# Attention score and running-max path of the graph-attention layers rebuilt on stacked buffers, with the row group size changed

A Trainium2 kernel in raw Bass, reviewed for correctness before it was run.

## The reference

~~~python
import numpy as np
import jax
import jax.numpy as jnp
def _softmax(x, axis=-1):
    return jax.nn.softmax(x, axis=axis)
def _gelu(x):
    return jax.nn.gelu(x, approximate=True)
def _silu(x):
    return jax.nn.silu(x)
def _sigmoid(x):
    return jax.nn.sigmoid(x)
def _layernorm(x, axis=-1, eps=1e-05):
    m = jnp.mean(x, axis=axis, keepdims=True)
    v = jnp.var(x, axis=axis, keepdims=True)
    return (x - m) / jnp.sqrt(v + eps)
def _scatter_add(tgt, idx, src, axis=0):
    return tgt.at[idx].add(src)
def _segment_sum(src, seg, n):
    return jax.ops.segment_sum(src, seg, n)
kernel_name = 'mk_gnn_resnorm_d2_gnn_r8_173e5e'
def setup_inputs(seed: int=0):
    np.random.seed(seed)
    _w = jnp.asarray
    def _rec_inputs():
        import jax
        import jax.numpy as jnp
        _gk = jax.random.key(seed)
        x = -0.000202 + 1 * jax.random.normal(jax.random.fold_in(_gk, 1), (6250, 128), jnp.float32)
        src = jax.random.randint(jax.random.fold_in(_gk, 2), (200000,), 0, 6250, jnp.int32)
        dst = jnp.minimum((6250 * jax.random.uniform(jax.random.fold_in(_gk, 3), (200000,)) ** 2.0).astype(jnp.int32), 49999)
        _o = jnp.argsort(dst, stable=True)
        src = src[_o]
        dst = dst[_o]
        return (x, src, dst)
    x, src, dst = _rec_inputs()
    def _L0_gnn_setup():
        import jax, jax.numpy as jnp
        import numpy as np
        N_NODES = 6250
        N_EDGES = 100000
        D_IN = 128
        U = 128
        H = 128
        key = jax.random.key(seed)
        ks = jax.random.split(key, 8)
        s = lambda d: 1.0 / np.sqrt(d)
        x = jax.random.normal(ks[0], (N_NODES, D_IN), dtype=jnp.float32)
        edge_index = jax.random.randint(ks[1], (2, N_EDGES), 0, N_NODES, dtype=jnp.int64)
        W1 = jax.random.normal(ks[2], (D_IN, U), dtype=jnp.float32) * s(D_IN)
        b1 = jax.random.normal(ks[3], (U,), dtype=jnp.float32) * 0.01
        W2 = jax.random.normal(ks[4], (2 * U, H), dtype=jnp.float32) * s(2 * U)
        b2 = jax.random.normal(ks[5], (H,), dtype=jnp.float32) * 0.01
        W3 = jax.random.normal(ks[6], (H, H), dtype=jnp.float32) * s(H)
        b3 = jax.random.normal(ks[7], (H,), dtype=jnp.float32) * 0.01
        return {'x': x, 'edge_index': edge_index, 'W1': W1, 'b1': b1, 'W2': W2, 'b2': b2, 'W3': W3, 'b3': b3}
    _L0_gnn_all = _L0_gnn_setup()
    _L0_gnn_in = {k: v for k, v in _L0_gnn_all.items() if k in ('W1', 'b1', 'W2', 'b2', 'W3', 'b3')}
    del _L0_gnn_all
    def _L1_gnn_setup():
        import jax, jax.numpy as jnp
        import numpy as np
        NEG_SLOPE = 0.2
        def _gat_conv(x, W, att_src, att_dst, bias, src, dst, n_nodes):
            h = x @ W
            a_src = h @ att_src
            a_dst = h @ att_dst
            e = a_src[src] + a_dst[dst]
            e = jnp.where(e > 0, e, NEG_SLOPE * e)
            m = jax.ops.segment_max(e, dst, num_segments=n_nodes)
            ex = jnp.exp(e - m[dst])
            denom = jax.ops.segment_sum(ex, dst, num_segments=n_nodes)
            alpha = ex / denom[dst]
            msg = alpha[:, None] * h[src]
            out = jax.ops.segment_sum(msg, dst, num_segments=n_nodes)
            return out + bias
        key = jax.random.key(seed)
        ks = jax.random.split(key, 12)
        N, E, F_in, H, F_out = (6250, 100000, 128, 128, 128)
        def glorot(k, shape):
            lim = float(np.sqrt(6.0 / sum(shape))) if len(shape) > 1 else float(np.sqrt(6.0 / shape[0]))
            return jax.random.uniform(k, shape, jnp.float32, -lim, lim)
        return {'x': jax.random.normal(ks[0], (N, F_in), jnp.float32), 'edge_index': jax.random.randint(ks[1], (2, E), 0, N, jnp.int64), 'W1': glorot(ks[2], (F_in, H)), 'att_src1': glorot(ks[3], (H,)), 'att_dst1': glorot(ks[4], (H,)), 'b1': jnp.zeros((H,), jnp.float32), 'W2': glorot(ks[5], (H, F_out)), 'att_src2': glorot(ks[6], (F_out,)), 'att_dst2': glorot(ks[7], (F_out,)), 'b2': jnp.zeros((F_out,), jnp.float32)}
    _L1_gnn_all = _L1_gnn_setup()
    _L1_gnn_in = {k: v for k, v in _L1_gnn_all.items() if k in ('W1', 'att_src1', 'att_dst1', 'b1', 'W2', 'att_src2', 'att_dst2', 'b2')}
    del _L1_gnn_all
    return {'x': x, 'src': src, 'dst': dst, 'L0_gnn_W1': _L0_gnn_in['W1'], 'L0_gnn_b1': _L0_gnn_in['b1'], 'L0_gnn_W2': _L0_gnn_in['W2'], 'L0_gnn_b2': _L0_gnn_in['b2'], 'L0_gnn_W3': _L0_gnn_in['W3'], 'L0_gnn_b3': _L0_gnn_in['b3'], 'L1_gnn_W1': _L1_gnn_in['W1'], 'L1_gnn_att_src1': _L1_gnn_in['att_src1'], 'L1_gnn_att_dst1': _L1_gnn_in['att_dst1'], 'L1_gnn_b1': _L1_gnn_in['b1'], 'L1_gnn_W2': _L1_gnn_in['W2'], 'L1_gnn_att_src2': _L1_gnn_in['att_src2'], 'L1_gnn_att_dst2': _L1_gnn_in['att_dst2'], 'L1_gnn_b2': _L1_gnn_in['b2']}
def reference(x, src, dst, L0_gnn_W1, L0_gnn_b1, L0_gnn_W2, L0_gnn_b2, L0_gnn_W3, L0_gnn_b3, L1_gnn_W1, L1_gnn_att_src1, L1_gnn_att_dst1, L1_gnn_b1, L1_gnn_W2, L1_gnn_att_src2, L1_gnn_att_dst2, L1_gnn_b2):
    import jax
    import jax.numpy as jnp
    def _L0_gnn_ref(x, edge_index, W1, b1, W2, b2, W3, b3):
        import jax, jax.numpy as jnp
        import numpy as np
        N_NODES = 6250
        N_EDGES = 100000
        D_IN = 128
        U = 128
        H = 128
        h = x @ W1 + b1
        src = edge_index[0]
        dst = edge_index[1]
        h_i = h[dst]
        h_j = h[src]
        e = jnp.concatenate([h_i, h_j - h_i], axis=-1)
        m = jax.nn.relu(e @ W2 + b2)
        m = jax.nn.relu(m @ W3 + b3)
        out = jax.ops.segment_max(m, dst, num_segments=N_NODES)
        return jax.nn.relu(out)
    def _L1_gnn_ref(x, edge_index, W1, att_src1, att_dst1, b1, W2, att_src2, att_dst2, b2):
        import jax, jax.numpy as jnp
        import numpy as np
        NEG_SLOPE = 0.2
        def _gat_conv(x, W, att_src, att_dst, bias, src, dst, n_nodes):
            h = x @ W
            a_src = h @ att_src
            a_dst = h @ att_dst
            e = a_src[src] + a_dst[dst]
            e = jnp.where(e > 0, e, NEG_SLOPE * e)
            m = jax.ops.segment_max(e, dst, num_segments=n_nodes)
            ex = jnp.exp(e - m[dst])
            denom = jax.ops.segment_sum(ex, dst, num_segments=n_nodes)
            alpha = ex / denom[dst]
            msg = alpha[:, None] * h[src]
            out = jax.ops.segment_sum(msg, dst, num_segments=n_nodes)
            return out + bias
        n_nodes = x.shape[0]
        loops = jnp.arange(n_nodes, dtype=edge_index.dtype)
        src = jnp.concatenate([edge_index[0], loops])
        dst = jnp.concatenate([edge_index[1], loops])
        h = _gat_conv(x, W1, att_src1, att_dst1, b1, src, dst, n_nodes)
        h = jax.nn.relu(h)
        h = _gat_conv(h, W2, att_src2, att_dst2, b2, src, dst, n_nodes)
        return jax.nn.relu(h)
    edge_index = jnp.stack([src, dst])
    x = _layernorm(x + _L0_gnn_ref(x, edge_index, L0_gnn_W1, L0_gnn_b1, L0_gnn_W2, L0_gnn_b2, L0_gnn_W3, L0_gnn_b3), axis=-1)
    x = _layernorm(x + _L1_gnn_ref(x, edge_index, L1_gnn_W1, L1_gnn_att_src1, L1_gnn_att_dst1, L1_gnn_b1, L1_gnn_W2, L1_gnn_att_src2, L1_gnn_att_dst2, L1_gnn_b2), axis=-1)
    return x
_drawn_inputs = setup_inputs
def setup_inputs(seed=0):
    import zlib
    import numpy as np
    out = dict(_drawn_inputs(seed))
    spreads = {'L1_gnn_b1': (0.0, 0.1), 'L1_gnn_b2': (0.0, 0.1)}
    factors = {'L0_gnn_b1': 8.0,
     'L0_gnn_b2': 8.0,
     'L0_gnn_b3': 6.629,
     'L1_gnn_att_dst1': 8.0,
     'L1_gnn_att_src2': 5.759,
     'L1_gnn_att_dst2': 8.0}
    for name, (base, spread) in spreads.items():
        noise = np.random.default_rng([zlib.crc32(name.encode()), seed]).standard_normal(out[name].shape)
        drawn = base * np.exp(spread * noise) if base else spread * noise
        out[name] = jnp.asarray(drawn.astype(out[name].dtype))
    for name, factor in factors.items():
        out[name] = (out[name] * factor).astype(out[name].dtype)
    return out
~~~

## The kernel before

This version passed the check below.

Parts that the change does not touch are left out, as marked.

~~~python
from contextlib import ExitStack
import concourse.bass as bass
from concourse import mybir
from concourse.alu_op_type import AluOpType as ALU
F32 = mybir.dt.float32
I32 = mybir.dt.int32
BF16, I16 = mybir.dt.bfloat16, mybir.dt.int16
ACT = mybir.ActivationFunctionType
AX_X = mybir.AxisListType.X
P = 128
BIG = 1.0e30
SLOPE = 0.2
EPS = 1e-5
class Tally:
    def __init__(self, sem):
        self.sem, self.n = sem, 0
    def up(self, n=1):
        self.n += n
        return self.sem
def cut(total, size, small):
    at, groups = 0, []
    while at < total:
# ... lines 23 to 32 left out
def edge_network(nc, t, out):
    N, F = t["x"].shape
    L = t["src"].shape[1]
    NB = -(-N // P)
    NP = NB * P
    FULL, REST = N // P, N % P
    G, RING, AHEAD = 8, 6, 4
    G1, RING1, PIECE = 9, 3, 7
    PIECES = -(-NB // PIECE)
    W = F + 2
    batches = [(k, min(k + 7, NB)) for k in range(0, NB, 7)]
    B = len(batches)
    groups, groups1 = cut(L, G, 4), cut(L, G1, 5)
    NG, NG1 = len(groups), len(groups1)
    CB = -(-L // P)
    BL = CB * P
    WINDOWS = NP + P
    P_compact = nc.dram_tensor("P_compact", (WINDOWS, F), F32).ap()
    rank_rows = nc.dram_tensor("rank_rows", (2, P * BL), BF16).ap()
    first_ranks = nc.dram_tensor("first_ranks", (1, P * CB), I32).ap()
    Q_table = nc.dram_tensor("Q_table", (NP, F), F32).ap()
    H_table = nc.dram_tensor("H_table", (NP, W), F32).ap()
    run_max = nc.dram_tensor("run_max", (P * L, F), F32).ap()
    run_sum = nc.dram_tensor("run_sum", (P * L, W), F32).ap()
    bounds_table = nc.dram_tensor("bounds_table", (NP, 2), F32).ap()
    ad_edges = nc.dram_tensor("ad_edges", (P * L, 1), F32).ap()
    with ExitStack() as ctx:
        def sb(name, shape, dt=F32):
            return ctx.enter_context(nc.sbuf_tensor(name, shape, dt))
        def sem(name):
            return ctx.enter_context(nc.semaphore(name))
# ... lines 64 to 100 left out
        cf_i, cf_part = sb("cf_i", [P, CB], I32), sb("cf_part", [P, 2, CB], I32)
        cf_f = sb("cf_f", [P, 2, CB])
        hot_low = ring_a[:, 0:CB * P].rearrange("p (k e) -> p k e", e=P)
        hot_high = ring_a[:, CB * P:CB * (P + NB)].rearrange("p (k e) -> p k e", e=NB)
        s = {n: sb(n, [P, NB]) for n in (
            "cnt", "base", "cfle", "row_f", "ends", "starts", "empty", "negE", "s0", "s3",
            "rstd", "centre", "ad", "ad_end")}
        row_i, end_i, start_i, place_i = (sb(n, [P, NB], I32) for n in ("row_i", "end_i", "start_i", "place_i"))
        zero_wide = sb("zero_wide", [P, L // 3])
        zero_tile = zero_wide[:, 0:W]
        assert L % 3 == 0
        r = {n: sb("r_" + n, [P, P]) for n in ("dfirst", "dlast", "link", "adl", "rs", "ma", "ms", "l", "cc")}
        state, state_shift = sb("state", [P, P]), sb("state_shift", [P, 3, P])
        fix, fix_s, fix_i = sb("fix", [P, W]), sb("fix_s", [P, 5]), sb("fix_i", [P, 1], I32)
        first_start_i, first_bounds = sb("first_start_i", [P, 1], I32), sb("first_bounds", [P, 2])
        bounds_sb, fix_f = sb("bounds_sb", [P, NB, 2]), sb("fix_f", [P, 3])
        two = sb("two", [P, 2, NB])
        stats, moments = sb("stats", [P, NB, 6]), sb("moments", [P, NB, 2])
        dcol = sb("dcol", [P, 2])
        gz, gd, gw = (sb(n, [P, G1]) for n in ("gz", "gd", "gw"))
        gmm = sb("gmm", [P, 2, G1 + 1])
        ge, gc = sb("ge", [P, 2, G1]), sb("gc", [P, 2, G1])
        ad_first = sb("ad_first", [P, 1])
        ps = [ctx.enter_context(nc.psum_tensor(f"ps{i}", [P, 512], F32)) for i in range(8)]
        blocks_ps = ps[2][:, :].bitcast(BF16)[:, 0:PIECE * P].rearrange("p (k e) -> p k e", e=P)
        dst_rows = ring_a[:, :].bitcast(I32)[:, 0:NP].rearrange("p (k e) -> p k e", e=P)
        below = ring_a[:, 0:NP].rearrange("p (k e) -> p k e", e=P)
        p_stage, q_stage = nodes(tab_flat, F), nodes(ring_b, F)
# ... lines 129 to 142 left out
        NQ = len(quads)
# ... lines 144 to 146 left out
        NPICK = len(by_product)
# ... lines 148 to 196 left out
        proj_turned, proj_copied, proj_made, proj_att, proj_tab = (
            sem(n) for n in ("proj_turned", "proj_copied", "proj_made", "proj_att", "proj_tab"))
        split_high, split_rest, split_mid, split_low = (
            sem(n) for n in ("split_high", "split_rest", "split_mid", "split_low"))
        coded, hot_made, picked, row_added, blocks_put = (
            sem(n) for n in ("coded", "hot_made", "picked", "row_added", "blocks_put"))
        scores_made, scores_exped, scaled, summed, mm_made = (
            sem(n) for n in ("scores_made", "scores_exped", "scaled", "summed", "mm_made"))
        skip_made, last_spread, carry_made, carry_exped, state_made, state_turned = (
            sem(n) for n in ("skip_made", "last_spread", "carry_made", "carry_exped", "state_made", "state_turned"))
        fix_scored, fix_exped, fix_made = sem("fix_scored"), sem("fix_exped"), sem("fix_made")
        end_scored, end_exped, end_weighed, own_scaled, out_summed = (
            sem(n) for n in ("end_scored", "end_exped", "end_weighed", "own_scaled", "out_summed"))
        def sync_program(sync):
# ... lines 211 to 237 left out
            def load_windows(g):
# ... lines 239 to 242 left out
                for j in range(j0, j1, 4):
# ... lines 244 to 246 left out
                    for i in range(n):
                        sync.dma_start(w_ring[:, slot, j + i - j0, :], P_compact[bass.ds(at[i], P), :]).then_inc(w_landed[slot], 16)
            sync.wait_ge(p_scattered, 16 * NB)
            sync.wait_ge(firsts_loaded, 16)
# ... lines 251 to 266 left out
            for layer in range(2):
                def load_src_row(g):
# ... lines 269 to 271 left out
                    j = groups1[g][1] - 1
                    sync.dma_start(src_row[:, at % 2, :], t["srcL"][j:j + 1, :].to_broadcast([P, P])).then_inc(row_landed[at % 2], 16)
                sync.wait_ge(ad_scattered, 16 * NB * (layer + 1))
                sync.dma_start(ad_exp[:, :], ad_edges.rearrange("(p l) a -> p (l a)", p=P)).then_inc(ad_loaded, 16)
                load_src_row(2)
                load_src_row(3)
                for g, (j0, j1) in enumerate(groups1):
                    if g + 4 in picks:
                        load_src_row(g + 4)
                    sync.wait_ge(summed, layer * L + j1)
                    sync.dma_start(run_sum.rearrange("(p l) f -> p l f", p=P)[:, j0:j1, :],
                                   r_ring[:, g % RING1, 0:j1 - j0, :]).then_inc(r_stored[g % RING1], 16)
                if layer == 0:
                    for b in range(B):
                        store_tables(B + b)
                else:
                    for b, (k0, k1) in enumerate(batches):
# ... lines 289 to 294 left out
        def pool_program(pool):
# ... lines 296 to 304 left out
            pool.iota(iota_col_i[:, :], pattern=[[0, 1]], base=0, channel_multiplier=1).then_inc(consts_made, 1)
            pool.iota(block_at_i[:, :], pattern=[[P, PIECE]], base=0, channel_multiplier=0).then_inc(consts_made, 1)
            pool.iota(next_i[:, :], pattern=[[P, NB]], base=1, channel_multiplier=1).then_inc(consts_made, 1)
            pool.memset(x_sb[:, NB - 1, :], 0.0).then_inc(blanks_made, 1)
# ... lines 309 to 332 left out
            for k in range(NB):
                pool.indirect_dma_start(
                    out=P_compact, out_offset=bass.IndirectOffsetOnAxis(ap=place_i[:, k:k + 1], axis=0),
                    in_=p_stage[:, k, :], in_offset=None, bounds_check=WINDOWS - 1, oob_is_err=False).then_inc(p_scattered, 16)
            pool.wait_ge(bounds_stored, 16)
            pool.wait_ge(dst_loaded, 16)
# ... lines 339 to 394 left out
        def scalar_program(scalar):
# ... lines 396 to 452 left out
            def store_max(g):
                j0, j1 = groups[g]
                scalar.wait_ge(evacuated, last_of[g] + 1)
                scalar.dma_start(run_max.rearrange("(c p) f -> p c f", p=P)[:, j0:j1, :],
                                 o_ring[:, g % RING, 0:j1 - j0, :]).then_inc(o_stored[g % RING], 16)
            scalar.wait_ge(ranks_stored, 32)
            scalar.wait_ge(p_scattered, 16 * NB)
# ... lines 460 to 470 left out
            def root(at, n):
                scalar.wait_ge(spread_made, n + 1)
                scalar.activation(s["rstd"][:, at], s["rstd"][:, at], ACT.Sqrt).then_inc(rooted, 1)
            def normalise(k0, k1, n):
                scalar.wait_ge(centred, n + 1)
                for k in range(k0, k1):
                    scalar.activation(x_sb[:, k, :], x_sb[:, k, :], ACT.Identity, bias=s["centre"][:, k:k + 1],
                                      scale=s["rstd"][:, k:k + 1]).then_inc(normed, 1)
            def project(pc, function):
                k0, k1 = batches[pc % B]
# ... lines 481 to 483 left out
                for q, (c0, n) in enumerate(triples7[pc % B]):
                    blk = ps[2 + q % 2][:, 0:n * W].rearrange("p (k f) -> p k f", f=W)
                    scalar.wait_ge(proj_att, 2 * (3 * pc + q + 1))
                    scalar.activation(tab[:, c0:c0 + n, 0:F], blk[:, :, 0:F], ACT.Copy).then_inc(proj_tab, 1)
                at, rest = slice(k0, k1), rest_space[:, 0:(k1 - k0) * W].rearrange("p (k f) -> p k f", f=W)
                scalar.wait_ge(proj_tab, 3 * pc + 3)
                scalar.activation(split[:, at, 0, :], tab[:, at, :], ACT.Copy).then_inc(split_high, 1)
                scalar.wait_ge(split_rest, pc + 1)
                scalar.activation(split[:, at, 1, :], rest, ACT.Copy).then_inc(split_mid, 1)
                scalar.wait_ge(split_low, pc + 1)
            scalar.wait_ge(scan_done, NQ)
# ... lines 495 to 501 left out
            for layer in range(2):
# ... lines 503 to 511 left out
                if layer:
                    scalar.wait_ge(out_summed, layer * B)
                code_of(2)
                for g, (j0, j1) in enumerate(groups1):
                    slot, n, par = g % RING1, j1 - j0, g % 2
                    scalar.wait_ge(scores_made, layer * NG1 + g + 1)
                    scalar.activation(ge[:, par, 0:n], ge[:, par, 0:n], ACT.Exp).then_inc(scores_exped, 1)
                    scalar.activation(gc[:, par, 0:n], gc[:, par, 0:n], ACT.Exp).then_inc(scores_exped, 1)
                    scalar.wait_ge(scores_exped, 2 * (layer * NG1 + g + 1))
                    for i in range(n):
                        scalar.activation(h_ring[:, slot, i, 0:F + 1], h_ring[:, slot, i, 0:F + 1], ACT.Copy,
                                          scale=ge[:, par, i:i + 1]).then_inc(scaled, 1)
                        if g + 3 in picks and i == G1 - 1:
                            code_of(g + 3)
                scalar.wait_ge(carry_made, layer + 1)
                scalar.activation(r["ma"][:, :], r["ma"][:, :], ACT.Exp).then_inc(carry_exped, 1)
                scalar.activation(r["cc"][:, :], r["cc"][:, :], ACT.Exp).then_inc(carry_exped, 1)
                scalar.wait_ge(fix_scored, layer + 1)
                scalar.activation(fix_s[:, 3:5], fix_s[:, 3:5], ACT.Exp).then_inc(fix_exped, 1)
                scalar.wait_ge(h_stored, 16 * B * (layer + 1))
                for b, (k0, k1) in enumerate(batches):
                    at, u = slice(k0, k1), layer * B + b
                    scalar.wait_ge(end_scored, u + 1)
                    scalar.activation(two[:, :, at], two[:, :, at], ACT.Exp).then_inc(end_exped, 1)
                    scalar.wait_ge(end_weighed, u + 1)
                    for k in range(k0, k1):
                        scalar.activation(tab[:, k, 0:F], tab[:, k, 0:F], ACT.Copy, scale=two[:, 1, k:k + 1]).then_inc(own_scaled, 1)
                    if layer == 0 and b >= 1:
                        project(B + b - 1, ACT.Relu)
# ... lines 541 to 550 left out
        def vector_program(vector):
            vector.wait_ge(consts_made, 8)
            vector.wait_ge(cf_loaded, 32)
            vector.tensor_copy(iota_row[:, :], iota_i[:, :]).then_inc(dve.up(), 1)
            vector.tensor_scalar(cf_part[:, 0, :], cf_i[:, :], P - 1, None, ALU.bitwise_and).then_inc(dve.up(), 1)
            vector.tensor_scalar(cf_part[:, 1, :], cf_i[:, :], 7, None, ALU.logical_shift_right).then_inc(dve.up(), 1)
            vector.wait_ge(dve.sem, dve.n)
            vector.tensor_copy(cf_f[:, :, :], cf_part[:, :, :]).then_inc(dve.up(), 1)
            vector.wait_ge(dve.sem, dve.n)
            vector.tensor_tensor(hot_high, iota_row[:, 0:NB].unsqueeze(1).to_broadcast([P, CB, NB]),
                                 cf_f[:, 1, :].unsqueeze(2).to_broadcast([P, CB, NB]), ALU.is_equal).then_inc(hist_hot, 1)
            vector.tensor_tensor(hot_low, iota_row[:, :].unsqueeze(1).to_broadcast([P, CB, P]),
                                 cf_f[:, 0, :].unsqueeze(2).to_broadcast([P, CB, P]), ALU.is_equal).then_inc(hist_hot, 1)
            vector.wait_ge(hist_done, 1)
            vector.tensor_copy(s["cnt"][:, :], ps[0][:, 0:NB]).then_inc(cnt_made, 1)
            def count_up(o, call):
# ... lines 567 to 570 left out
                vector.wait_ge(dve.sem, dve.n)
                vector.tensor_tensor(s["base"][:, :], s["base"][:, :], s["s0"][:, :], ALU.subtract).then_inc(dve.up(), 1)
                vector.wait_ge(dve.sem, dve.n)
                vector.tensor_tensor(o, ps[1][:, 0:NB], s["base"][:, :], ALU.add).then_inc(dve.up(), 1)
                vector.wait_ge(dve.sem, dve.n)
            count_up(s["cfle"][:, :], 1)
            vector.tensor_scalar(s["row_f"][:, :], s["cfle"][:, :], -1.0, 0.0, ALU.add, ALU.max).then_inc(dve.up(), 1)
            vector.wait_ge(dve.sem, dve.n)
            vector.tensor_copy(row_i[:, :], s["row_f"][:, :]).then_inc(rows_made, 1)
            vector.tensor_copy(next_n[:, :], next_i[:, :]).then_inc(dve.up(), 1)
            vector.tensor_copy(block_at[:, :, :], block_at_i[:, :].unsqueeze(2).to_broadcast([P, PIECE, P])).then_inc(dve.up(), 1)
            vector.tensor_copy(ident_b[:, :], ident[:, :]).then_inc(dve.up(), 1)
            for c in range(PIECES):
                vector.tensor_scalar(code_bias[:, c:c + 1], iota_col_i[:, :], -1.0, float(-c * PIECE * P), ALU.mult, ALU.add).then_inc(dve.up(), 1)
            vector.tensor_copy(iota_col[:, :], iota_col_i[:, :]).then_inc(dve.up(), 1)
            vector.wait_ge(dve.sem, dve.n)
            vector.wait_ge(w_loaded, 16 * 15)
            vector.tensor_tensor(weights["Wpq"][:, 0:F], weights["W2a"][:, :], weights["W2b"][:, :], ALU.subtract).then_inc(folded, 1)
            vector.tensor_copy(weights["Wpq"][:, F:2 * F], weights["W2b"][:, :]).then_inc(folded, 1)
            def count_rows(b):
# ... lines 591 to 700 left out
            def scan_quad(i):
# ... lines 702 to 709 left out
                vector.tensor_tensor_scan(
                    scanned[:, b, 0:n * P], b_ring[:, g % RING, 1, a * P:(a + n) * P], ps[2 + b][:, 0:n * P],
                    initial, ALU.add, ALU.max).then_inc(scan_done, 1)
            spread_ranks(0)
            for i in range(NQ + 1):
# ... lines 715 to 718 left out
            def spread_of(k0, k1):
# ... lines 720 to 724 left out
                vector.wait_ge(dve.sem, dve.n)
                vector.tensor_scalar(s["rstd"][:, k0:k1], moments[:, k0:k1, 1], EPS, None, ALU.add).then_inc(spread_made, 1)
            def centre(k0, k1, n):
                at = slice(k0, k1)
                vector.wait_ge(rooted, n + 1)
                vector.reciprocal(s["rstd"][:, at], s["rstd"][:, at]).then_inc(dve.up(), 1)
                vector.wait_ge(dve.sem, dve.n)
                vector.scalar_tensor_tensor(out=s["centre"][:, at], in0=moments[:, at, 0], scalar=-1.0,
                                            in1=s["rstd"][:, at], op0=ALU.mult, op1=ALU.mult).then_inc(centred, 1)
            def project(pc):
                k0, k1 = batches[pc % B]
                for q, (c0, n) in enumerate(triples7[pc % B]):
                    blk = ps[2 + q % 2][:, 0:n * W].rearrange("p (k f) -> p k f", f=W)
                    vector.wait_ge(proj_made, 3 * pc + q + 1)
                    vector.tensor_copy(tab[:, c0:c0 + n, F + 1], blk[:, :, F]).then_inc(proj_att, 1)
                    vector.tensor_copy(s["ad"][:, c0:c0 + n], blk[:, :, F + 1]).then_inc(proj_att, 1)
                at, rest = slice(k0, k1), rest_space[:, 0:(k1 - k0) * W].rearrange("p (k f) -> p k f", f=W)
                vector.wait_ge(split_high, pc + 1)
                vector.tensor_tensor(rest, tab[:, at, :], split[:, at, 0, :], ALU.subtract).then_inc(split_rest, 1)
                vector.wait_ge(split_mid, pc + 1)
                vector.tensor_tensor(split[:, at, 2, :], rest, split[:, at, 1, :], ALU.subtract).then_inc(split_low, 1)
            vector.wait_ge(scan_done, NQ)
            vector.memset(tab[:, :, F:F + 1], 1.0).then_inc(ones_made, 1)
            for b, (k0, k1) in enumerate(batches):
# ... lines 749 to 753 left out
                vector.scalar_tensor_tensor(out=x_sb[:, k0:k1, :], in0=E0[:, k0:k1, :], scalar=0.0,
                                            in1=x_sb[:, k0:k1, :], op0=ALU.max, op1=ALU.add).then_inc(dve.up(), 1)
                vector.wait_ge(dve.sem, dve.n)
                spread_of(k0, k1)
# ... lines 758 to 761 left out
            for layer in range(2):
                vector.wait_ge(ad_loaded, 16 * (layer + 1))
                vector.wait_ge(adx_loaded, 16 * (layer + 1))
                vector.wait_ge(proj_tab, 3 * B * (layer + 1))
                vector.wait_ge(proj_copied, 2 * B * (layer + 1))
                vector.wait_ge(proj_att, 6 * B * (layer + 1))
                own_all = two[:, 1, :]
                vector.tensor_tensor(own_all, tab[:, :, F + 1], s["ad"][:, :], ALU.add).then_inc(dve.up(), 1)
                vector.tensor_tensor(s["ad_end"][:, :], s["ad"][:, :], s["negE"][:, :], ALU.add).then_inc(dve.up(), 1)
                vector.wait_ge(dve.sem, dve.n)
                vector.scalar_tensor_tensor(out=own_all, in0=own_all, scalar=SLOPE, in1=own_all,
                                            op0=ALU.mult, op1=ALU.max).then_inc(dve.up(), 1)
                keep = ring_b[:, 0:L]
                vector.tensor_scalar(keep, neg[:, :], 0.0, None, ALU.is_ge).then_inc(dve.up(), 1)
                vector.tensor_copy(ad_exp[:, 0:1], ad_first[:, :]).then_inc(dve.up(), 1)
                vector.wait_ge(dve.sem, dve.n)
                vector.tensor_tensor_scan(ring_b[:, L:2 * L], keep, ad_exp[:, :], 0.0, ALU.mult, ALU.add).then_inc(dve.up(), 1)
                vector.wait_ge(dve.sem, dve.n)
                vector.tensor_copy(ad_exp[:, :], ring_b[:, L:2 * L]).then_inc(dve.up(), 1)
                vector.wait_ge(dve.sem, dve.n)
                def pick(g, c):
# ... lines 783 to 788 left out
                                         blocks_ps[:, 0:k1 - k0, :], ALU.is_equal).then_inc(hot_made, 1)
                def add_parts(g):
                    at = layer * NPICK + picks[g]
                    parts = ps[at % 2][:, 0:3 * W].rearrange("p (s f) -> p f s", s=3)
                    vector.wait_ge(picked, (at + 1) * PIECES)
                    vector.tensor_reduce(h_ring[:, g % RING1, G1 - 1, :], parts, AX_X, ALU.add).then_inc(row_added, 1)
                previous, prev_max = zero_tile[:, 0:F + 1], zero_tile[:, F + 1:W]
                vector.memset(gmm[:, 1, G1:G1 + 1], 0.0).then_inc(dve.up(), 1)
                vector.wait_ge(dve.sem, dve.n)
                vector.wait_ge(blocks_put, PIECE * (layer + 1))
                pn = G1
                for g, (j0, j1) in enumerate(groups1):
                    slot, n, par, gi = g % RING1, j1 - j0, g % 2, layer * NG1 + g
                    vector.wait_ge(h_landed[slot], h_value[gi])
                    if g in picks:
                        vector.wait_ge(row_added, layer * NPICK + picks[g] + 1)
                    if g >= RING1:
                        vector.wait_ge(r_stored[slot], r_value[gi - RING1])
                    a_src, top = h_ring[:, slot, 0:n, F + 1], r_ring[:, slot, 0:n, F + 1]
                    ngs, ads = neg[:, j0:j1], ad_exp[:, j0:j1]
                    mm = gmm[:, par, :]
                    vector.tensor_tensor_scan(top, ngs, a_src, prev_max, ALU.add, ALU.max).then_inc(dve.up(), 1)
                    vector.tensor_tensor(gz[:, 0:n], a_src, ads, ALU.add).then_inc(dve.up(), 1)
                    vector.wait_ge(dve.sem, dve.n - 1)
                    vector.tensor_tensor(gd[:, 0:n], top, ads, ALU.add).then_inc(dve.up(), 1)
                    vector.tensor_copy(mm[:, 0:1], gmm[:, 1 - par, pn:pn + 1]).then_inc(dve.up(), 1)
                    vector.wait_ge(dve.sem, dve.n - 1)
                    vector.scalar_tensor_tensor(out=mm[:, 1:n + 1], in0=gd[:, 0:n], scalar=SLOPE, in1=gd[:, 0:n],
                                                op0=ALU.mult, op1=ALU.max).then_inc(dve.up(), 1)
                    vector.scalar_tensor_tensor(out=gw[:, 0:n], in0=gz[:, 0:n], scalar=SLOPE, in1=gz[:, 0:n],
                                                op0=ALU.mult, op1=ALU.max).then_inc(dve.up(), 1)
                    vector.wait_ge(dve.sem, dve.n)
                    if g >= 2:
                        vector.wait_ge(scaled, layer * L + groups1[g - 2][1])
                    vector.tensor_tensor(ge[:, par, 0:n], gw[:, 0:n], mm[:, 1:n + 1], ALU.subtract).then_inc(dve.up(), 1)
                    vector.tensor_tensor(gz[:, 0:n], mm[:, 0:n], mm[:, 1:n + 1], ALU.subtract).then_inc(dve.up(), 1)
                    vector.wait_ge(dve.sem, dve.n)
                    vector.tensor_tensor(gc[:, par, 0:n], gz[:, 0:n], ngs, ALU.add).then_inc(scores_made, 1)
                    if g + 2 in picks:
                        pick(g + 2, 0)
                    vector.wait_ge(scores_exped, 2 * (gi + 1))
                    for i in range(n):
                        vector.wait_ge(scaled, layer * L + j0 + i + 1)
                        vector.scalar_tensor_tensor(
                            out=r_ring[:, slot, i, 0:F + 1], in0=previous, scalar=gc[:, par, i:i + 1],
                            in1=h_ring[:, slot, i, 0:F + 1], op0=ALU.mult, op1=ALU.add).then_inc(summed, 1)
                        previous = r_ring[:, slot, i, 0:F + 1]
                        if g + 2 in picks and i + 1 < PIECES:
                            pick(g + 2, i + 1)
                        vector.wait_ge(summed, layer * L + j0 + i + 1)
                        if g + 1 in picks and i == G1 - 1:
                            add_parts(g + 1)
                    prev_max = r_ring[:, slot, n - 1, F + 1:W]
                    pn = n
                vector.memset(fix[:, :], 0.0).then_inc(skip_made, 1)
                vector.wait_ge(last_spread, 4 * (layer + 1))
                vector.tensor_copy(r["adl"][:, :], ps[6][:, 0:P]).then_inc(dve.up(), 1)
                vector.tensor_tensor_scan(r["rs"][:, :], r["link"][:, :], ps[5][:, 0:P], -BIG, ALU.add, ALU.max).then_inc(dve.up(), 1)
                vector.memset(r["cc"][:, :], 0.0).then_inc(dve.up(), 1)
                vector.wait_ge(dve.sem, dve.n)
                vector.tensor_tensor(r["ma"][:, :], ps[5][:, 0:P], r["adl"][:, :], ALU.add).then_inc(dve.up(), 1)
                vector.tensor_tensor(r["ms"][:, :], r["rs"][:, :], r["adl"][:, :], ALU.add).then_inc(dve.up(), 1)
                vector.wait_ge(dve.sem, dve.n)
                vector.scalar_tensor_tensor(out=r["ma"][:, :], in0=r["ma"][:, :], scalar=SLOPE, in1=r["ma"][:, :],
                                            op0=ALU.mult, op1=ALU.max).then_inc(dve.up(), 1)
                vector.scalar_tensor_tensor(out=r["ms"][:, :], in0=r["ms"][:, :], scalar=SLOPE, in1=r["ms"][:, :],
                                            op0=ALU.mult, op1=ALU.max).then_inc(dve.up(), 1)
                vector.wait_ge(dve.sem, dve.n)
                vector.tensor_tensor(r["ma"][:, :], r["ma"][:, :], r["ms"][:, :], ALU.subtract).then_inc(dve.up(), 1)
                vector.tensor_tensor(r["cc"][:, 1:P], r["ms"][:, 0:P - 1], r["ms"][:, 1:P], ALU.subtract).then_inc(dve.up(), 1)
                vector.wait_ge(dve.sem, dve.n)
                vector.tensor_tensor(r["cc"][:, :], r["cc"][:, :], r["link"][:, :], ALU.add).then_inc(carry_made, 1)
                vector.wait_ge(carry_exped, 2 * (layer + 1))
                vector.tensor_tensor(r["l"][:, :], ps[7][:, 0:P], r["ma"][:, :], ALU.mult).then_inc(dve.up(), 1)
                vector.wait_ge(dve.sem, dve.n)
                vector.tensor_tensor(r["ma"][:, :], ps[4][:, 0:P], r["ma"][:, :], ALU.mult).then_inc(dve.up(), 1)
                vector.memset(state_shift[:, :, :], 0.0).then_inc(dve.up(), 1)
                vector.wait_ge(dve.sem, dve.n)
                vector.tensor_tensor_scan(state[:, :], r["cc"][:, :], r["ma"][:, :], 0.0, ALU.mult, ALU.add).then_inc(dve.up(), 1)
                vector.wait_ge(dve.sem, dve.n)
                vector.tensor_copy(state_shift[:, 0, 1:P], state[:, 0:P - 1]).then_inc(state_made, 1)
                vector.wait_ge(state_made, 3 * layer + 1)
                vector.tensor_tensor_scan(state[:, :], r["cc"][:, :], r["l"][:, :], 0.0, ALU.mult, ALU.add).then_inc(dve.up(), 1)
                vector.wait_ge(dve.sem, dve.n)
                vector.tensor_copy(state_shift[:, 1, 1:P], state[:, 0:P - 1]).then_inc(state_made, 1)
                vector.tensor_copy(state_shift[:, 2, 1:P], r["rs"][:, 0:P - 1]).then_inc(state_made, 1)
                vector.wait_ge(state_turned, 3 * (layer + 1))
                vector.wait_ge(fix_loaded, 16 * (layer + 1))
                ad_f = ad_first[:, 0:1]
                sc = fix_s
                vector.tensor_copy(sc[:, 0:1], fix[:, F + 1:W]).then_inc(dve.up(), 1)
                vector.tensor_copy(sc[:, 1:2], ps[6][:, 0:1]).then_inc(dve.up(), 1)
                vector.wait_ge(dve.sem, dve.n)
                vector.tensor_tensor(sc[:, 2:3], sc[:, 0:1], sc[:, 1:2], ALU.max).then_inc(dve.up(), 1)
                vector.wait_ge(dve.sem, dve.n)
                vector.tensor_copy(fix[:, F + 1:W], sc[:, 2:3]).then_inc(dve.up(), 1)
                vector.wait_ge(dve.sem, dve.n)
                vector.tensor_scalar(sc[:, 0:3], sc[:, 0:3], ad_f, None, ALU.add).then_inc(dve.up(), 1)
                vector.wait_ge(dve.sem, dve.n)
                vector.scalar_tensor_tensor(out=sc[:, 0:3], in0=sc[:, 0:3], scalar=SLOPE, in1=sc[:, 0:3],
                                            op0=ALU.mult, op1=ALU.max).then_inc(dve.up(), 1)
                vector.wait_ge(dve.sem, dve.n)
                vector.tensor_scalar(sc[:, 3:5], sc[:, 0:2], sc[:, 2:3], None, ALU.subtract).then_inc(fix_scored, 1)
                vector.wait_ge(fix_exped, layer + 1)
                vector.tensor_scalar(fix[:, 0:F + 1], fix[:, 0:F + 1], sc[:, 3:4], None, ALU.mult).then_inc(fix_made, 1)
                vector.wait_ge(fix_made, 3 * layer + 1)
                vector.scalar_tensor_tensor(out=fix[:, 0:F], in0=ps[4][:, 0:F], scalar=sc[:, 4:5], in1=fix[:, 0:F],
                                            op0=ALU.mult, op1=ALU.add).then_inc(fix_made, 1)
                vector.scalar_tensor_tensor(out=fix[:, F:F + 1], in0=ps[5][:, 0:1], scalar=sc[:, 4:5], in1=fix[:, F:F + 1],
                                            op0=ALU.mult, op1=ALU.add).then_inc(fix_made, 1)
                name = "c1" if layer == 0 else "c2"
                for b, (k0, k1) in enumerate(batches):
                    at, n, u = slice(k0, k1), k1 - k0, layer * B + b
                    end_score, own_score, top, both = two[:, 0, at], two[:, 1, at], s["s0"][:, at], two[:, :, at]
                    vector.wait_ge(node_rows[b], node_value(b, 3 + layer))
                    vector.tensor_tensor(end_score, E1[:, at, F + 1], s["ad_end"][:, at], ALU.add).then_inc(dve.up(), 1)
                    vector.wait_ge(dve.sem, dve.n)
                    vector.scalar_tensor_tensor(out=end_score, in0=end_score, scalar=SLOPE, in1=end_score,
                                                op0=ALU.mult, op1=ALU.max).then_inc(dve.up(), 1)
                    vector.wait_ge(dve.sem, dve.n)
                    vector.tensor_tensor(top, end_score, own_score, ALU.max).then_inc(dve.up(), 1)
                    vector.wait_ge(dve.sem, dve.n)
                    vector.tensor_tensor(both, both, top.unsqueeze(1).to_broadcast([P, 2, n]), ALU.subtract).then_inc(end_scored, 1)
                    vector.wait_ge(end_exped, u + 1)
                    vector.tensor_tensor(s["s3"][:, at], E1[:, at, F], end_score, ALU.mult).then_inc(dve.up(), 1)
                    vector.wait_ge(dve.sem, dve.n)
                    vector.tensor_tensor(s["s3"][:, at], s["s3"][:, at], own_score, ALU.add).then_inc(dve.up(), 1)
                    vector.wait_ge(dve.sem, dve.n)
                    vector.reciprocal(s["s3"][:, at], s["s3"][:, at]).then_inc(dve.up(), 1)
                    vector.wait_ge(dve.sem, dve.n)
                    vector.tensor_tensor(both, both, s["s3"][:, at].unsqueeze(1).to_broadcast([P, 2, n]), ALU.mult).then_inc(end_weighed, 1)
                    vector.wait_ge(end_weighed, u + 1)
                    for k in range(k0, k1):
# ... lines 922 to 927 left out
                    vector.tensor_tensor(E1[:, at, 0:F], E1[:, at, 0:F],
                                         bias[name][:, :].unsqueeze(1).to_broadcast([P, n, F]), ALU.add).then_inc(out_summed, 1)
                    if layer == 0:
                        if b >= 1:
# ... lines 932 to 934 left out
                    vector.scalar_tensor_tensor(out=x_sb[:, at, :], in0=E1[:, at, 0:F], scalar=0.0,
                                                in1=x_sb[:, at, :], op0=ALU.max, op1=ALU.add).then_inc(dve.up(), 1)
                    vector.wait_ge(dve.sem, dve.n)
                    spread_of(k0, k1)
# ... lines 939 to 943 left out
        def tensor_program(tensor):
# ... lines 945 to 1062 left out
            for layer in range(2):
# ... lines 1064 to 1078 left out
                for g in by_product:
                    for c in range(PIECES):
                        pick(g, c)
                slot, n = (NG1 - 1) % RING1, groups1[-1][1] - groups1[-1][0]
                whole_last = r_ring[:, slot, n - 1, :]
                tensor.wait_ge(summed, (layer + 1) * L)
                tensor.transpose(ps[4][:, 0:P], whole_last[:, 0:F], ident[:, :]).then_inc(last_spread, 1)
                spread(whole_last[:, F + 1:W], ps[5][:, 0:P]).then_inc(last_spread, 1)
                spread(ad_exp[:, L - 1:L], ps[6][:, 0:P]).then_inc(last_spread, 1)
                spread(whole_last[:, F:F + 1], ps[7][:, 0:P]).then_inc(last_spread, 1)
                tensor.wait_ge(state_made, 3 * (layer + 1))
                for i in range(3):
                    tensor.transpose(ps[4 + i][:, 0:P], state_shift[:, i, :], ident[:, :]).then_inc(state_turned, 1)
                if layer == 0:
                    for b in range(B):
# ... lines 1094 to 1100 left out
_NAMES = {"x": "x", "srcT": "src", "src": "src", "srcL": "src", "dst": "dst", "W1": "L0_gnn_W1", "b1": "L0_gnn_b1", "W2": "L0_gnn_W2",
# ... lines 1102 to 1104 left out
def kernel(**inputs):
# ... lines 1106 to 1108 left out
    N, F = inputs["x"].shape
    E = inputs["src"].shape[0]
    L = -(-E // 128)
    nc = bacc.Bacc("TRN2", target_bir_lowering=False, num_devices=1)
    arrays, aps = {}, {}
    for short, name in _NAMES.items():
# ... lines 1115 to 1122 left out
        aps[short] = nc.dram_tensor(f"in_{short}", a.shape, mybir.dt.from_np(a.dtype), kind="ExternalInput").ap()
    out = nc.dram_tensor("out", (N, F), F32, kind="ExternalOutput").ap()
# ... lines 1125 to 1128 left out
~~~

## The change

The running maximum of each segment is now taken over the full score, source term plus destination term. The destination term therefore no longer has to be added again for the carries between partitions, the boundary fix and the node ends. Raw scores and maxima sit in one double-buffered tile `gz`, so a single leaky step, a single subtract and a single Exp serve both the edge weights and the carry weights. The scalar engine copies the maxima into the last column of `r_ring`, announced by `tops_put`, which relieves the vector engine. Groups shrink from nine rows to eight.

~~~diff
--- before.py
+++ after.py
@@ -36,9 +36,9 @@
     NB = -(-N // P)
     NP = NB * P
     FULL, REST = N // P, N % P
     G, RING, AHEAD = 8, 6, 4
-    G1, RING1, PIECE = 9, 3, 7
+    G1, RING1, PIECE = 8, 3, 7
     PIECES = -(-NB // PIECE)
     W = F + 2
     batches = [(k, min(k + 7, NB)) for k in range(0, NB, 7)]
     B = len(batches)
@@ -103,24 +103,24 @@
         hot_low = ring_a[:, 0:CB * P].rearrange("p (k e) -> p k e", e=P)
         hot_high = ring_a[:, CB * P:CB * (P + NB)].rearrange("p (k e) -> p k e", e=NB)
         s = {n: sb(n, [P, NB]) for n in (
             "cnt", "base", "cfle", "row_f", "ends", "starts", "empty", "negE", "s0", "s3",
-            "rstd", "centre", "ad", "ad_end")}
+            "rstd", "centre", "ad")}
         row_i, end_i, start_i, place_i = (sb(n, [P, NB], I32) for n in ("row_i", "end_i", "start_i", "place_i"))
         zero_wide = sb("zero_wide", [P, L // 3])
         zero_tile = zero_wide[:, 0:W]
         assert L % 3 == 0
-        r = {n: sb("r_" + n, [P, P]) for n in ("dfirst", "dlast", "link", "adl", "rs", "ma", "ms", "l", "cc")}
+        r = {n: sb("r_" + n, [P, P]) for n in ("dfirst", "dlast", "link", "rs", "ma", "ms", "l", "cc")}
         state, state_shift = sb("state", [P, P]), sb("state_shift", [P, 3, P])
         fix, fix_s, fix_i = sb("fix", [P, W]), sb("fix_s", [P, 5]), sb("fix_i", [P, 1], I32)
         first_start_i, first_bounds = sb("first_start_i", [P, 1], I32), sb("first_bounds", [P, 2])
         bounds_sb, fix_f = sb("bounds_sb", [P, NB, 2]), sb("fix_f", [P, 3])
         two = sb("two", [P, 2, NB])
         stats, moments = sb("stats", [P, NB, 6]), sb("moments", [P, NB, 2])
         dcol = sb("dcol", [P, 2])
-        gz, gd, gw = (sb(n, [P, G1]) for n in ("gz", "gd", "gw"))
-        gmm = sb("gmm", [P, 2, G1 + 1])
-        ge, gc = sb("ge", [P, 2, G1]), sb("gc", [P, 2, G1])
+        gz, gl = sb("gz", [P, 2, 2, G1 + 1]), sb("gl", [P, 2, G1 + 1])
+        gl_pairs = gl[:, :, :].rearrange("p r c -> p (r c)")[:, 1:1 + 2 * G1].rearrange("p (r c) -> p r c", c=G1)
+        gw = sb("gw", [P, 2, 2, G1])
         ad_first = sb("ad_first", [P, 1])
         ps = [ctx.enter_context(nc.psum_tensor(f"ps{i}", [P, 512], F32)) for i in range(8)]
         blocks_ps = ps[2][:, :].bitcast(BF16)[:, 0:PIECE * P].rearrange("p (k e) -> p k e", e=P)
         dst_rows = ring_a[:, :].bitcast(I32)[:, 0:NP].rearrange("p (k e) -> p k e", e=P)
@@ -199,10 +199,10 @@
         split_high, split_rest, split_mid, split_low = (
             sem(n) for n in ("split_high", "split_rest", "split_mid", "split_low"))
         coded, hot_made, picked, row_added, blocks_put = (
             sem(n) for n in ("coded", "hot_made", "picked", "row_added", "blocks_put"))
-        scores_made, scores_exped, scaled, summed, mm_made = (
-            sem(n) for n in ("scores_made", "scores_exped", "scaled", "summed", "mm_made"))
+        scores_made, scores_exped, scaled, summed, tops_put = (
+            sem(n) for n in ("scores_made", "scores_exped", "scaled", "summed", "tops_put"))
         skip_made, last_spread, carry_made, carry_exped, state_made, state_turned = (
             sem(n) for n in ("skip_made", "last_spread", "carry_made", "carry_exped", "state_made", "state_turned"))
         fix_scored, fix_exped, fix_made = sem("fix_scored"), sem("fix_exped"), sem("fix_made")
         end_scored, end_exped, end_weighed, own_scaled, out_summed = (
@@ -278,8 +278,9 @@
                 for g, (j0, j1) in enumerate(groups1):
                     if g + 4 in picks:
                         load_src_row(g + 4)
                     sync.wait_ge(summed, layer * L + j1)
+                    sync.wait_ge(tops_put, layer * NG1 + g + 1)
                     sync.dma_start(run_sum.rearrange("(p l) f -> p l f", p=P)[:, j0:j1, :],
                                    r_ring[:, g % RING1, 0:j1 - j0, :]).then_inc(r_stored[g % RING1], 16)
                 if layer == 0:
                     for b in range(B):
@@ -514,14 +515,16 @@
                 code_of(2)
                 for g, (j0, j1) in enumerate(groups1):
                     slot, n, par = g % RING1, j1 - j0, g % 2
                     scalar.wait_ge(scores_made, layer * NG1 + g + 1)
-                    scalar.activation(ge[:, par, 0:n], ge[:, par, 0:n], ACT.Exp).then_inc(scores_exped, 1)
-                    scalar.activation(gc[:, par, 0:n], gc[:, par, 0:n], ACT.Exp).then_inc(scores_exped, 1)
-                    scalar.wait_ge(scores_exped, 2 * (layer * NG1 + g + 1))
+                    scalar.activation(gw[:, par, :, 0:n], gw[:, par, :, 0:n], ACT.Exp).then_inc(scores_exped, 1)
+                    if g >= RING1:
+                        scalar.wait_ge(r_stored[slot], r_value[layer * NG1 + g - RING1])
+                    scalar.activation(r_ring[:, slot, 0:n, F + 1], gz[:, par, 1, 1:n + 1], ACT.Copy).then_inc(tops_put, 1)
+                    scalar.wait_ge(scores_exped, layer * NG1 + g + 1)
                     for i in range(n):
                         scalar.activation(h_ring[:, slot, i, 0:F + 1], h_ring[:, slot, i, 0:F + 1], ACT.Copy,
-                                          scale=ge[:, par, i:i + 1]).then_inc(scaled, 1)
+                                          scale=gw[:, par, 0, i:i + 1]).then_inc(scaled, 1)
                         if g + 3 in picks and i == G1 - 1:
                             code_of(g + 3)
                 scalar.wait_ge(carry_made, layer + 1)
                 scalar.activation(r["ma"][:, :], r["ma"][:, :], ACT.Exp).then_inc(carry_exped, 1)
@@ -766,9 +769,8 @@
                 vector.wait_ge(proj_copied, 2 * B * (layer + 1))
                 vector.wait_ge(proj_att, 6 * B * (layer + 1))
                 own_all = two[:, 1, :]
                 vector.tensor_tensor(own_all, tab[:, :, F + 1], s["ad"][:, :], ALU.add).then_inc(dve.up(), 1)
-                vector.tensor_tensor(s["ad_end"][:, :], s["ad"][:, :], s["negE"][:, :], ALU.add).then_inc(dve.up(), 1)
                 vector.wait_ge(dve.sem, dve.n)
                 vector.scalar_tensor_tensor(out=own_all, in0=own_all, scalar=SLOPE, in1=own_all,
                                             op0=ALU.mult, op1=ALU.max).then_inc(dve.up(), 1)
                 keep = ring_b[:, 0:L]
@@ -791,10 +793,10 @@
                     at = layer * NPICK + picks[g]
                     parts = ps[at % 2][:, 0:3 * W].rearrange("p (s f) -> p f s", s=3)
                     vector.wait_ge(picked, (at + 1) * PIECES)
                     vector.tensor_reduce(h_ring[:, g % RING1, G1 - 1, :], parts, AX_X, ALU.add).then_inc(row_added, 1)
-                previous, prev_max = zero_tile[:, 0:F + 1], zero_tile[:, F + 1:W]
-                vector.memset(gmm[:, 1, G1:G1 + 1], 0.0).then_inc(dve.up(), 1)
+                previous = zero_tile[:, 0:F + 1]
+                vector.memset(gz[:, :, :, :], 0.0).then_inc(dve.up(), 1)
                 vector.wait_ge(dve.sem, dve.n)
                 vector.wait_ge(blocks_put, PIECE * (layer + 1))
                 pn = G1
                 for g, (j0, j1) in enumerate(groups1):
@@ -803,56 +805,51 @@
                     if g in picks:
                         vector.wait_ge(row_added, layer * NPICK + picks[g] + 1)
                     if g >= RING1:
                         vector.wait_ge(r_stored[slot], r_value[gi - RING1])
-                    a_src, top = h_ring[:, slot, 0:n, F + 1], r_ring[:, slot, 0:n, F + 1]
-                    ngs, ads = neg[:, j0:j1], ad_exp[:, j0:j1]
-                    mm = gmm[:, par, :]
-                    vector.tensor_tensor_scan(top, ngs, a_src, prev_max, ALU.add, ALU.max).then_inc(dve.up(), 1)
-                    vector.tensor_tensor(gz[:, 0:n], a_src, ads, ALU.add).then_inc(dve.up(), 1)
+                    a_src, ngs, ads = h_ring[:, slot, 0:n, F + 1], neg[:, j0:j1], ad_exp[:, j0:j1]
+                    z, last = gz[:, par, :, :], gz[:, 1 - par, 1, pn:pn + 1]
+                    if g >= 2:
+                        vector.wait_ge(tops_put, gi - 1)
+                    vector.tensor_tensor(z[:, 0, 1:n + 1], a_src, ads, ALU.add).then_inc(dve.up(), 1)
+                    vector.tensor_copy(z[:, 1, 0:1], last).then_inc(dve.up(), 1)
                     vector.wait_ge(dve.sem, dve.n - 1)
-                    vector.tensor_tensor(gd[:, 0:n], top, ads, ALU.add).then_inc(dve.up(), 1)
-                    vector.tensor_copy(mm[:, 0:1], gmm[:, 1 - par, pn:pn + 1]).then_inc(dve.up(), 1)
-                    vector.wait_ge(dve.sem, dve.n - 1)
-                    vector.scalar_tensor_tensor(out=mm[:, 1:n + 1], in0=gd[:, 0:n], scalar=SLOPE, in1=gd[:, 0:n],
-                                                op0=ALU.mult, op1=ALU.max).then_inc(dve.up(), 1)
-                    vector.scalar_tensor_tensor(out=gw[:, 0:n], in0=gz[:, 0:n], scalar=SLOPE, in1=gz[:, 0:n],
+                    vector.tensor_tensor_scan(z[:, 1, 1:n + 1], ngs, z[:, 0, 1:n + 1], last, ALU.add, ALU.max).then_inc(dve.up(), 1)
+                    vector.wait_ge(dve.sem, dve.n)
+                    vector.scalar_tensor_tensor(out=gl[:, :, 0:n + 1], in0=z[:, :, 0:n + 1], scalar=SLOPE, in1=z[:, :, 0:n + 1],
                                                 op0=ALU.mult, op1=ALU.max).then_inc(dve.up(), 1)
                     vector.wait_ge(dve.sem, dve.n)
                     if g >= 2:
                         vector.wait_ge(scaled, layer * L + groups1[g - 2][1])
-                    vector.tensor_tensor(ge[:, par, 0:n], gw[:, 0:n], mm[:, 1:n + 1], ALU.subtract).then_inc(dve.up(), 1)
-                    vector.tensor_tensor(gz[:, 0:n], mm[:, 0:n], mm[:, 1:n + 1], ALU.subtract).then_inc(dve.up(), 1)
+                    vector.tensor_tensor(gw[:, par, :, 0:n], gl_pairs[:, :, 0:n],
+                                         gl[:, 1:2, 1:n + 1].to_broadcast([P, 2, n]), ALU.subtract).then_inc(dve.up(), 1)
                     vector.wait_ge(dve.sem, dve.n)
-                    vector.tensor_tensor(gc[:, par, 0:n], gz[:, 0:n], ngs, ALU.add).then_inc(scores_made, 1)
+                    vector.tensor_tensor(gw[:, par, 1, 0:n], gw[:, par, 1, 0:n], ngs, ALU.add).then_inc(scores_made, 1)
                     if g + 2 in picks:
                         pick(g + 2, 0)
-                    vector.wait_ge(scores_exped, 2 * (gi + 1))
+                    vector.wait_ge(scores_exped, gi + 1)
                     for i in range(n):
                         vector.wait_ge(scaled, layer * L + j0 + i + 1)
                         vector.scalar_tensor_tensor(
-                            out=r_ring[:, slot, i, 0:F + 1], in0=previous, scalar=gc[:, par, i:i + 1],
+                            out=r_ring[:, slot, i, 0:F + 1], in0=previous, scalar=gw[:, par, 1, i:i + 1],
                             in1=h_ring[:, slot, i, 0:F + 1], op0=ALU.mult, op1=ALU.add).then_inc(summed, 1)
                         previous = r_ring[:, slot, i, 0:F + 1]
                         if g + 2 in picks and i + 1 < PIECES:
                             pick(g + 2, i + 1)
                         vector.wait_ge(summed, layer * L + j0 + i + 1)
                         if g + 1 in picks and i == G1 - 1:
                             add_parts(g + 1)
-                    prev_max = r_ring[:, slot, n - 1, F + 1:W]
                     pn = n
                 vector.memset(fix[:, :], 0.0).then_inc(skip_made, 1)
-                vector.wait_ge(last_spread, 4 * (layer + 1))
-                vector.tensor_copy(r["adl"][:, :], ps[6][:, 0:P]).then_inc(dve.up(), 1)
+                vector.wait_ge(last_spread, 3 * (layer + 1))
                 vector.tensor_tensor_scan(r["rs"][:, :], r["link"][:, :], ps[5][:, 0:P], -BIG, ALU.add, ALU.max).then_inc(dve.up(), 1)
                 vector.memset(r["cc"][:, :], 0.0).then_inc(dve.up(), 1)
                 vector.wait_ge(dve.sem, dve.n)
-                vector.tensor_tensor(r["ma"][:, :], ps[5][:, 0:P], r["adl"][:, :], ALU.add).then_inc(dve.up(), 1)
-                vector.tensor_tensor(r["ms"][:, :], r["rs"][:, :], r["adl"][:, :], ALU.add).then_inc(dve.up(), 1)
+                vector.tensor_copy(r["ma"][:, :], ps[5][:, 0:P]).then_inc(dve.up(), 1)
                 vector.wait_ge(dve.sem, dve.n)
                 vector.scalar_tensor_tensor(out=r["ma"][:, :], in0=r["ma"][:, :], scalar=SLOPE, in1=r["ma"][:, :],
                                             op0=ALU.mult, op1=ALU.max).then_inc(dve.up(), 1)
-                vector.scalar_tensor_tensor(out=r["ms"][:, :], in0=r["ms"][:, :], scalar=SLOPE, in1=r["ms"][:, :],
+                vector.scalar_tensor_tensor(out=r["ms"][:, :], in0=r["rs"][:, :], scalar=SLOPE, in1=r["rs"][:, :],
                                             op0=ALU.mult, op1=ALU.max).then_inc(dve.up(), 1)
                 vector.wait_ge(dve.sem, dve.n)
                 vector.tensor_tensor(r["ma"][:, :], r["ma"][:, :], r["ms"][:, :], ALU.subtract).then_inc(dve.up(), 1)
                 vector.tensor_tensor(r["cc"][:, 1:P], r["ms"][:, 0:P - 1], r["ms"][:, 1:P], ALU.subtract).then_inc(dve.up(), 1)
@@ -873,18 +870,15 @@
                 vector.tensor_copy(state_shift[:, 1, 1:P], state[:, 0:P - 1]).then_inc(state_made, 1)
                 vector.tensor_copy(state_shift[:, 2, 1:P], r["rs"][:, 0:P - 1]).then_inc(state_made, 1)
                 vector.wait_ge(state_turned, 3 * (layer + 1))
                 vector.wait_ge(fix_loaded, 16 * (layer + 1))
-                ad_f = ad_first[:, 0:1]
                 sc = fix_s
                 vector.tensor_copy(sc[:, 0:1], fix[:, F + 1:W]).then_inc(dve.up(), 1)
                 vector.tensor_copy(sc[:, 1:2], ps[6][:, 0:1]).then_inc(dve.up(), 1)
                 vector.wait_ge(dve.sem, dve.n)
                 vector.tensor_tensor(sc[:, 2:3], sc[:, 0:1], sc[:, 1:2], ALU.max).then_inc(dve.up(), 1)
                 vector.wait_ge(dve.sem, dve.n)
                 vector.tensor_copy(fix[:, F + 1:W], sc[:, 2:3]).then_inc(dve.up(), 1)
-                vector.wait_ge(dve.sem, dve.n)
-                vector.tensor_scalar(sc[:, 0:3], sc[:, 0:3], ad_f, None, ALU.add).then_inc(dve.up(), 1)
                 vector.wait_ge(dve.sem, dve.n)
                 vector.scalar_tensor_tensor(out=sc[:, 0:3], in0=sc[:, 0:3], scalar=SLOPE, in1=sc[:, 0:3],
                                             op0=ALU.mult, op1=ALU.max).then_inc(dve.up(), 1)
                 vector.wait_ge(dve.sem, dve.n)
@@ -900,9 +894,9 @@
                 for b, (k0, k1) in enumerate(batches):
                     at, n, u = slice(k0, k1), k1 - k0, layer * B + b
                     end_score, own_score, top, both = two[:, 0, at], two[:, 1, at], s["s0"][:, at], two[:, :, at]
                     vector.wait_ge(node_rows[b], node_value(b, 3 + layer))
-                    vector.tensor_tensor(end_score, E1[:, at, F + 1], s["ad_end"][:, at], ALU.add).then_inc(dve.up(), 1)
+                    vector.tensor_tensor(end_score, E1[:, at, F + 1], s["negE"][:, at], ALU.add).then_inc(dve.up(), 1)
                     vector.wait_ge(dve.sem, dve.n)
                     vector.scalar_tensor_tensor(out=end_score, in0=end_score, scalar=SLOPE, in1=end_score,
                                                 op0=ALU.mult, op1=ALU.max).then_inc(dve.up(), 1)
                     vector.wait_ge(dve.sem, dve.n)
@@ -1081,11 +1075,11 @@
                         pick(g, c)
                 slot, n = (NG1 - 1) % RING1, groups1[-1][1] - groups1[-1][0]
                 whole_last = r_ring[:, slot, n - 1, :]
                 tensor.wait_ge(summed, (layer + 1) * L)
+                tensor.wait_ge(tops_put, (layer + 1) * NG1)
                 tensor.transpose(ps[4][:, 0:P], whole_last[:, 0:F], ident[:, :]).then_inc(last_spread, 1)
                 spread(whole_last[:, F + 1:W], ps[5][:, 0:P]).then_inc(last_spread, 1)
-                spread(ad_exp[:, L - 1:L], ps[6][:, 0:P]).then_inc(last_spread, 1)
                 spread(whole_last[:, F:F + 1], ps[7][:, 0:P]).then_inc(last_spread, 1)
                 tensor.wait_ge(state_made, 3 * (layer + 1))
                 for i in range(3):
                     tensor.transpose(ps[4 + i][:, 0:P], state_shift[:, i, :], ident[:, :]).then_inc(state_turned, 1)
~~~

## The check

The check is the build for the chip, then a run in the instruction-level simulator with its race detector on. The run must end, and the outputs must be finite and agree with the reference within bounds. The ways it can end:

A. it passes
B. a data race: two accesses to the same memory (SBUF, PSUM or DRAM) that nothing orders, a PSUM bank conflict among them
C. a semaphore race: a wait that different increments can meet, or an increment or clear that is not ordered with a wait and can change what the wait sees
D. deadlock or hang: instructions wait on each other for ever, whether the build finds the cycle, the simulator stops, or the run times out
E. NaN or inf turns up in an output or on the way
F. wrong values: finite, but they differ from the reference by more than the check allows
G. a read of memory that was never written or still holds another tile's data, or an access out of bounds
H. the build refuses the kernel: no space, an operand or instruction that the hardware rules do not allow, or a check of the builder such as low-precision accumulation
I. the chip stops the program with an error

## The review, before the run

**`r_ring`, now with two writers.** Vector writes columns `0:F + 1`, counted by `summed`. Scalar writes column `F + 1`, counted by `tops_put`. The bytes are disjoint.
- The store waits for both counts: `sync.wait_ge(summed, layer * L + j1)` and `sync.wait_ge(tops_put, layer * NG1 + g + 1)`.
- Before reusing a slot, scalar waits on `r_stored[slot]` with `r_value[layer * NG1 + g - RING1]`, the value vector also uses.
- The next increment of that semaphore needs this group's own `tops_put`, so the wait is not ambiguous.
- For `g < 3` in layer 1, the order comes through vector's waits in layer 0 and then `scores_made`.
- The transposes of `whole_last` wait for `tops_put` at `(layer + 1) * NG1`.

**`gz`, two parities.** Vector writes it; scalar reads row 1, columns 1..n, after `scores_made`.
- Reuse at `g` waits for `tops_put >= gi - 1`, which is exactly the count once group `gi - 2` is copied.
- The layer 1 memset follows `last_spread`, which tensor raised only after every `tops_put` of layer 0.
- The first `last` is `gz[:, 1, 1, 8:9]`, inside the nine columns and zeroed.
- Column 0 of row 0 is read by the leaky step and holds the memset zero.

**`gl` and `gl_pairs`.** With G1 = 8 a row has 9 columns. The flat slice 1..16 is cut in eights, so row 0 is `gl[0, 1..8]` and row 1 starts at flat 9, which is `gl[1, 0]`. The subtract therefore gives leaky(z_i) − leaky(top_i) and leaky(top_{i−1}) − leaky(top_i). For n < 8, only written columns are read. `gl` belongs to vector alone, with `dve.sem` waits between write, read and rewrite.

**`gw`.** Rewriting at `g` waits for `scaled` of group `g - 2`. Vector has already waited for that group's Exp and for its own `summed` reads. The subtract's writes to both rows are complete before the instruction that raises `scores_made`, because of the `dve.sem` wait in front of it; that instruction then adds `ngs` to row 1.

**Counts.**
- `scores_exped` is now one per group, and both visible waits use `gi + 1`.
- `last_spread` is one transpose plus two spreads, 3 per layer, against `3 * (layer + 1)`.
- `tops_put` is NG1 per layer.
- Waiting for `dve.n - 1` before the scan covers the score add; the copy into column 0 touches other bytes.

**Deadlock.** Scalar at g needs the store of g − 3. That store needs `summed` and `tops_put` of g − 3, both already past. Vector had the same dependence before.

**Algebra.** The destination term is constant within a segment and rounding is monotone, so max(a) + ad equals max(a + ad).
- Across segments, `ngs` adds −1e30 to the carry term and Exp gives 0.
- The carry uses `rs` with the term included, and a linked partition has the same node. The boundary fix stores the same kind of maximum.
- `end_score` adds only `negE`, so `s["ad"]` may be overwritten by the interleaved projection of layer 1.
- `own_all` still adds `s["ad"]`.

**Operands.** `ma` is first copied out of `ps[5]`, so the leaky step does not take two PSUM inputs. The PSUM page of the Trainium skill says the second such input reads as zeros. All new patterns have matching shapes, fp32, with few free dimensions.

**Group size.** The `pick` calls need at least six rows for seven pieces, and eight suffice. `add_parts` and `code_of` fire at `i == G1 - 1`, so the groups feeding a pick must be full. That held for nine and should hold for eight, since `groups1`, `picks` and `NG1` are derived. A short last group, even of one row, works in the visible code.

**Least trust.** The definitions of `h_ring`, `r_ring`, `ring_b` and `cut` are not shown. RING1·G1·W falls from 3510 to 3120, while the scratch in `ring_b` spans 2L = 3126 columns. If something filled asynchronously were laid directly behind a ring inside `ring_b`, six columns would now overlap. Nothing visible says so: `q_stage` needs 6272 columns of `ring_b` and `keep` is plain scratch. Hidden uses of `adl`, `ad_end` or the old `scores_exped` counts are also possible but unlikely.

Chances: A 79, B 7, C 2, D 3, E 1, F 3, G 2, H 3, I 0.

Forecast: A

## The result

The version passed the check. It also gave the right result on a Trainium2 chip.

## Why

No run with a part left out is shown, so the broken variants named below are not run. The argument rests on the visible lines and on the passing result.

**Two writers of `r_ring`.** Vector fills columns `0:F + 1` and raises `summed`. Scalar fills column `F + 1` and raises `tops_put`. Both readers wait for both counts.
- The store has `sync.wait_ge(tops_put, layer * NG1 + g + 1)` beside the wait on `summed`.
- The transposes have `tensor.wait_ge(tops_put, (layer + 1) * NG1)`.
- For `g >= RING1`, scalar's copy waits on `r_stored[slot]`. That semaphore cannot rise again until this group's own `tops_put` lets its store go.
- With the old wait on `summed` alone, no wait would name the copy that the reader depends on.

**Reuse of `gz`.** Vector rewrites parity `par` two groups later, and scalar's copy must have read it by then. The wait is `vector.wait_ge(tops_put, gi - 1)`. After groups 0 to gi − 2 the count is exactly gi − 1. One less would no longer cover the copy of group gi − 2; the order would then rest on scalar's queue, since vector has already waited for `scaled` increments that scalar issues after that copy. In layer 1 the memset comes after vector's `last_spread` wait, and tensor raises that only after every `tops_put` of layer 0.

**The shifted view.** `gl` has two rows of G1 + 1 = 9 columns. `gl_pairs` takes flat columns 1 to 16 in runs of 8, so its second run starts at flat column 9, which is `gl[:, 1, 0]`. One subtract thus gives the edge exponent from z_i and the carry exponent from top_{i−1}. A slice starting at column 0 would take z_{i−1} for the first run, and the second run would start at z_8, giving wrong weights.
- Column 0 of row 0 is read by the leaky step and is never written by the groups. The memset of `gz` keeps it defined.

**`gw` for two engines.** The Exp covers both rows. Vector waits for `scores_exped` at `gi + 1`, one per group now. The old factor 2 would ask for more increments than have been raised by then. The rewrite two groups later waits for `scaled`, and vector's own reads as a scalar precede its waits on `summed`.

**The full score as running maximum.** Inside one segment the destination term is constant and fp32 rounding is monotone, so adding it before or after the maximum gives the same number. At a segment start `ngs` is meant to suppress the previous maximum.
- The additions were taken out of every visible later reader: the carry uses `rs` directly, the boundary fix no longer adds `ad_f`, and `end_score` adds only `negE`. One addition left behind would count the destination term twice.
- Dropping `ad_end` leaves the node ends with no read of `s["ad"]`. In layer 0 the next projection, one batch behind, rewrites parts of `s["ad"]` between the scores of the batches; `end_score` does not read it, and `own_all` has been computed earlier.

**PSUM.** `r["ma"]` is first copied from `ps[5]`, because the leaky step names its input twice. The Trainium skill's PSUM page says the second PSUM input of a VectorE instruction reads as zeros with no error.
- `last_spread` now rises three times per layer, and the wait is `3 * (layer + 1)`.

**Not settled by what is printed:** how `cut` and `picks` choose groups for size eight, how `neg` is filled at the first column of a partition, and how the fix is handled where a partition's first node differs from the previous partition's last. The passing result covers these for the inputs used and says nothing of other sizes.

## On a chip

This version also gave the right result on a Trainium2 chip, for these inputs. The VectorE page of the Trainium skill reports stale same-engine reads on the chip when no semaphore stands between two instructions, and the printed code of this path waits on `dve.sem` or on another count, such as `summed`, between such pairs.

## The review in hindsight

The forecast was right. What decided it was working the shared buffers out with numbers: the reuse wait "`tops_put >= gi - 1`, which is exactly the count once group `gi - 2` is copied", the flat slice where "row 1 starts at flat 9, which is `gl[1, 0]`", and three increments of `last_spread` per layer against the new wait. It also saw why the copy of `ps[5]` stands before the leaky step, and why `s["ad"]` may be overwritten.

One step is thinner than the rest. "The boundary fix stores the same kind of maximum" passes over partitions whose first node is not the last node of the partition before. There `ps[6][:, 0:1]` carries the destination term of another node, where the old code added `ad_first` to it. The printed lines do not show how such partitions are handled, and the review could have listed this among the open points. The overlap it raised in `ring_b` was rightly marked as having no visible support.

## What to carry to other kernels

When a column of a shared row moves to another engine, check that every reader of the whole row is ordered after the new writer, by a wait on its count or one that implies it, and that the new writer is ordered after the slot is free, as the old one was. When a term is folded into a stored value, list every later reader and check that each has lost exactly one addition. For a view that shifts one row of a stack against another, write out the flat indices at both ends of each run.
